# Audio tower: larger early-tile phase, later expert decision, re-spread routing-table arithmetic and re-timed row, weight and table loads on the sync queue

A Trainium2 kernel in raw Bass, reviewed for correctness before it was run.

## The reference

~~~python
import numpy as np
import jax
import jax.numpy as jnp
def _softmax(x, axis=-1):
    return jax.nn.softmax(x, axis=axis)
def _gelu(x):
    return jax.nn.gelu(x, approximate=True)
def _silu(x):
    return jax.nn.silu(x)
def _sigmoid(x):
    return jax.nn.sigmoid(x)
def _layernorm(x, axis=-1, eps=1e-5):
    m = jnp.mean(x, axis=axis, keepdims=True)
    v = jnp.var(x, axis=axis, keepdims=True)
    return (x - m) / jnp.sqrt(v + eps)
def _scatter_add(tgt, idx, src, axis=0):
    return tgt.at[idx].add(src)
def _segment_sum(src, seg, n):
    return jax.ops.segment_sum(src, seg, n)
kernel_name = 'mk_audio_tower_d1_tok_audfeat256_c0a4a2'
def setup_inputs(seed: int = 0):
    np.random.seed(seed)
    _w = jnp.asarray
    def _rec_inputs():
        import jax
        import jax.numpy as jnp
        _rk = jax.random.key(seed)
        x = (-0.000392918 + 0.999932 * jax.random.normal(jax.random.fold_in(_rk, 1), (128, 1000, 16), jnp.float32))
        return x
    x = _rec_inputs()
    def _L0_tok_setup():
        import jax, jax.numpy as jnp
        import numpy as np
        PATCH = 16
        STRIDE = 8
        EPS = 1e-05
        key = jax.random.key(seed)
        k1, k2, k3 = jax.random.split(key, 3)
        B, S, F, D = (128, 8192, 16, 256)
        in_dim = F * PATCH
        x = jax.random.normal(k1, (B, S, F), dtype=jnp.float32)
        bound = 1.0 / np.sqrt(in_dim)
        W = jax.random.uniform(k2, (D, in_dim), minval=-bound, maxval=bound, dtype=jnp.float32)
        b = jax.random.uniform(k3, (D,), minval=-bound, maxval=bound, dtype=jnp.float32)
        gamma = jnp.ones((D,), dtype=jnp.float32)
        beta = jnp.zeros((D,), dtype=jnp.float32)
        return {'x': x, 'W': W, 'b': b, 'gamma': gamma, 'beta': beta}
    _L0_tok_all = _L0_tok_setup()
    _L0_tok_in = {k: v for k, v in _L0_tok_all.items() if k in ('W', 'b', 'gamma', 'beta', )}
    del _L0_tok_all
    def _L0_attn_setup():
        import jax, jax.numpy as jnp
        import numpy as np
        B, N, D = (4, 4096, 256)
        key = jax.random.key(seed)
        ks = jax.random.split(key, 7)
        def xavier(k, shape):
            fan_in, fan_out = (shape[1], shape[0])
            a = jnp.sqrt(6.0 / (fan_in + fan_out))
            return jax.random.uniform(k, shape, jnp.float32, -a, a)
        return {'x': jax.random.normal(ks[0], (B, N, D), jnp.float32), 'Wq': xavier(ks[1], (D, D)), 'bq': jnp.zeros((D,), jnp.float32), 'Wk': xavier(ks[2], (D, D)), 'bk': jnp.zeros((D,), jnp.float32), 'Wv': xavier(ks[3], (D, D)), 'bv': jnp.zeros((D,), jnp.float32), 'scale': jnp.asarray([jnp.sqrt(jnp.float32(D))])}
    _L0_attn_all = _L0_attn_setup()
    _L0_attn_in = {k: v for k, v in _L0_attn_all.items() if k in ('Wq', 'bq', 'Wk', 'bk', 'Wv', 'bv', 'scale', )}
    del _L0_attn_all
    def _L0_ffn_setup():
        import jax, jax.numpy as jnp
        import numpy as np
        E, D, H, TOP_K = (6, 256, 256, 2)
        ROUTER_H = D // 2
        key = jax.random.key(seed)
        ks = jax.random.split(key, 12)
        s = 1.0 / np.sqrt(D)
        sh = 1.0 / np.sqrt(H)
        sr = 1.0 / np.sqrt(ROUTER_H)
        return {'features': jax.random.normal(ks[0], (8, 4096, D), dtype=jnp.float32), 'router_w1': jax.random.uniform(ks[1], (D, ROUTER_H), jnp.float32, -s, s), 'router_b1': jnp.zeros((ROUTER_H,), jnp.float32), 'router_w2': jax.random.uniform(ks[2], (ROUTER_H, E), jnp.float32, -sr, sr), 'router_b2': jnp.zeros((E,), jnp.float32), 'expert_w1': jax.random.uniform(ks[3], (E, D, H), jnp.float32, -s, s), 'expert_b1': jnp.zeros((E, H), jnp.float32), 'expert_w2': jax.random.uniform(ks[4], (E, H, H), jnp.float32, -sh, sh), 'expert_b2': jnp.zeros((E, H), jnp.float32), 'expert_w3': jax.random.uniform(ks[5], (E, H, D), jnp.float32, -sh, sh), 'expert_b3': jnp.zeros((E, D), jnp.float32)}
    _L0_ffn_all = _L0_ffn_setup()
    _L0_ffn_in = {k: v for k, v in _L0_ffn_all.items() if k in ('router_w1', 'router_b1', 'router_w2', 'router_b2', 'expert_w1', 'expert_b1', 'expert_w2', 'expert_b2', 'expert_w3', 'expert_b3', )}
    del _L0_ffn_all
    return {
        "x": x,
        "L0_tok_W": _L0_tok_in["W"],
        "L0_tok_b": _L0_tok_in["b"],
        "L0_tok_gamma": _L0_tok_in["gamma"],
        "L0_tok_beta": _L0_tok_in["beta"],
        "L0_attn_Wq": _L0_attn_in["Wq"],
        "L0_attn_bq": _L0_attn_in["bq"],
        "L0_attn_Wk": _L0_attn_in["Wk"],
        "L0_attn_bk": _L0_attn_in["bk"],
        "L0_attn_Wv": _L0_attn_in["Wv"],
        "L0_attn_bv": _L0_attn_in["bv"],
        "L0_attn_scale": _L0_attn_in["scale"],
        "L0_ffn_router_w1": _L0_ffn_in["router_w1"],
        "L0_ffn_router_b1": _L0_ffn_in["router_b1"],
        "L0_ffn_router_w2": _L0_ffn_in["router_w2"],
        "L0_ffn_router_b2": _L0_ffn_in["router_b2"],
        "L0_ffn_expert_w1": _L0_ffn_in["expert_w1"],
        "L0_ffn_expert_b1": _L0_ffn_in["expert_b1"],
        "L0_ffn_expert_w2": _L0_ffn_in["expert_w2"],
        "L0_ffn_expert_b2": _L0_ffn_in["expert_b2"],
        "L0_ffn_expert_w3": _L0_ffn_in["expert_w3"],
        "L0_ffn_expert_b3": _L0_ffn_in["expert_b3"],
    }
def reference(x, L0_tok_W, L0_tok_b, L0_tok_gamma, L0_tok_beta, L0_attn_Wq, L0_attn_bq, L0_attn_Wk, L0_attn_bk, L0_attn_Wv, L0_attn_bv, L0_attn_scale, L0_ffn_router_w1, L0_ffn_router_b1, L0_ffn_router_w2, L0_ffn_router_b2, L0_ffn_expert_w1, L0_ffn_expert_b1, L0_ffn_expert_w2, L0_ffn_expert_b2, L0_ffn_expert_w3, L0_ffn_expert_b3):
    import jax
    import jax.numpy as jnp
    def _L0_tok_ref(x, W, b, gamma, beta):
        import jax, jax.numpy as jnp
        import numpy as np
        PATCH = 16
        STRIDE = 8
        EPS = 1e-05
        B, S, F = x.shape
        starts = jnp.arange(0, S - PATCH + 1, STRIDE)
        idx = starts[:, None] + jnp.arange(PATCH)[None, :]
        patches = x[:, idx, :].reshape(B, idx.shape[0], PATCH * F)
        y = jnp.einsum('bpi,di->bpd', patches, W) + b
        mu = jnp.mean(y, axis=-1, keepdims=True)
        var = jnp.mean(jnp.square(y - mu), axis=-1, keepdims=True)
        return (y - mu) * jax.lax.rsqrt(var + EPS) * gamma + beta
    def _L0_attn_ref(x, Wq, bq, Wk, bk, Wv, bv, scale):
        import jax, jax.numpy as jnp
        import numpy as np
        B, N, D = (4, 4096, 256)
        q = jnp.einsum('bnd,ed->bne', x, Wq) + bq
        k = jnp.einsum('bnd,ed->bne', x, Wk) + bk
        v = jnp.einsum('bnd,ed->bne', x, Wv) + bv
        scores = jnp.einsum('bqd,bkd->bqk', q, k) / scale[0]
        attn = jax.nn.softmax(scores, axis=-1)
        out = jnp.einsum('bqk,bkd->bqd', attn, v)
        return out
    def _L0_ffn_ref(features, router_w1, router_b1, router_w2, router_b2, expert_w1, expert_b1, expert_w2, expert_b2, expert_w3, expert_b3):
        import jax, jax.numpy as jnp
        import numpy as np
        E, D, H, TOP_K = (6, 256, 256, 2)
        ROUTER_H = D // 2
        rh = jax.nn.relu(features @ router_w1 + router_b1)
        expert_logits = jax.nn.softmax(rh @ router_w2 + router_b2, axis=-1)
        top_w, top_i = jax.lax.top_k(expert_logits, TOP_K)
        routing_weights = jax.nn.softmax(top_w, axis=-1)
        h1 = jax.nn.relu(jnp.einsum('bsd,edh->bseh', features, expert_w1) + expert_b1)
        h2 = jax.nn.relu(jnp.einsum('bseh,ehf->bsef', h1, expert_w2) + expert_b2)
        expert_out = jnp.einsum('bsef,efo->bseo', h2, expert_w3) + expert_b3
        sel = jnp.take_along_axis(expert_out, top_i[:, :, :, None], axis=2)
        combined = jnp.sum(sel * routing_weights[..., None], axis=2)
        return combined
    h = _L0_tok_ref(x, L0_tok_W, L0_tok_b, L0_tok_gamma, L0_tok_beta)
    h = h + _L0_attn_ref(_layernorm(h, axis=-1), L0_attn_Wq, L0_attn_bq, L0_attn_Wk, L0_attn_bk, L0_attn_Wv, L0_attn_bv, L0_attn_scale)
    h = h + _L0_ffn_ref(_layernorm(h, axis=-1), L0_ffn_router_w1, L0_ffn_router_b1, L0_ffn_router_w2, L0_ffn_router_b2, L0_ffn_expert_w1, L0_ffn_expert_b1, L0_ffn_expert_w2, L0_ffn_expert_b2, L0_ffn_expert_w3, L0_ffn_expert_b3)
    return h
_drawn_inputs = setup_inputs
def setup_inputs(seed=0):
    import zlib
    import numpy as np
    out = dict(_drawn_inputs(seed))
    spreads = {'L0_tok_gamma': (1.0, 0.2),
     'L0_tok_beta': (0.0, 0.1),
     'L0_attn_bq': (0.0, 0.457),
     'L0_attn_bk': (0.0, 0.8),
     'L0_attn_bv': (0.0, 0.1),
     'L0_ffn_router_b1': (0.0, 0.1),
     'L0_ffn_router_b2': (0.0, 0.1),
     'L0_ffn_expert_b1': (0.0, 0.722),
     'L0_ffn_expert_b2': (0.0, 0.31),
     'L0_ffn_expert_b3': (0.0, 0.1)}
    factors = {}
    for name, (base, spread) in spreads.items():
        noise = np.random.default_rng([zlib.crc32(name.encode()), seed]).standard_normal(out[name].shape)
        drawn = base * np.exp(spread * noise) if base else spread * noise
        out[name] = jnp.asarray(drawn.astype(out[name].dtype))
    for name, factor in factors.items():
        out[name] = (out[name] * factor).astype(out[name].dtype)
    return out
~~~

## The kernel before

This version passed the check below.

Parts that the change does not touch are left out, as marked.

~~~python
from collections import namedtuple
from contextlib import ExitStack
import numpy as np
import concourse.bass as bass
from concourse import mybir
F32 = mybir.dt.float32
F32R = mybir.dt.float32r
BF16 = mybir.dt.bfloat16
I32 = mybir.dt.int32
U32 = mybir.dt.uint32
ALU = mybir.AluOpType
ACT = mybir.ActivationFunctionType
AX_X = mybir.AxisListType.X
P = 128
BATCH, SEQ, FEAT = 128, 1000, 16
PATCH, STRIDE = 16, 8
TOK = (SEQ - PATCH) // STRIDE + 1
ROWS_X = SEQ * FEAT // P
D = 256
DC = D // P
NE, TOPK = 6, 2
E8 = 8
EPS = 1e-5
GB = 4
G = BATCH // GB
GT = GB * TOK
NTOK = BATCH * TOK
DEPTH = 5
RING = 3
SENT = 4
KEPT = 4
TILE = 512
TB = TILE // P
HALF = TILE // 2
HB = HALF // P
REGION = NTOK + TILE
NT = (-(-NTOK * TOPK // HALF) - NE) // 2
NH = (NTOK * TOPK + NE * (HALF - 1)) // HALF - 2 * NT
REC = D + E8 + 1
SLOTS = 4
WSLOTS = 2
EARLY = 6
DECIDE = 19
NCHUNK = NE * 3 * DC
FIRST_CHUNKS = 4
assert 3 * FIRST_CHUNKS + G - 2 * FIRST_CHUNKS == NCHUNK
SMALL = 2 * DC + D + E8
LN1_N, AV_N, TOPK_N, POS_N = 15, 14, 23, 4
ADDED = 16 * TB
HALF_ADDED = 16 * HB
SPARE = -(-(NH + 2 * NT - NTOK * TOPK // HALF) * HALF // TILE)
YO = 4
TAILS = 8
ROW, EXPERT, NEW_W, NEW_SMALL, ADD_AT, COLS = range(6)
PADS_AT, TABLE_AT = 1, 20
NORMS = 3
HROW, HEXPERT, HOLD, HOLD_ODD, FOLLOW, HCOLS = range(6)
HALVES_AT = 27
FIRST_HALF, HALF_STEP = 18, 4
HALF_RING = 2
DRAIN = G + 1
Piece = namedtuple("Piece", "q half n blocks")
AFTER = [FIRST_HALF + HALF_STEP * k for k in range(NH)]
assert AFTER[-1] == NT - 1 and FIRST_HALF % 2 == 0 and HALF_STEP % 2 == 0
ORDER = []
for big in range(NT):
    ORDER.append(Piece(len(ORDER), False, big, TB))
    if big in AFTER:
        ORDER.append(Piece(len(ORDER), True, AFTER.index(big), HB))
BIG = [t for t in ORDER if not t.half]
HALVES = [t for t in ORDER if t.half]
assert (DECIDE + 1) * GT * TOPK > NE * (EARLY * TILE - 1)
def wait(eng, sem, value):
    if value <= 0:
        return
    eng.wait_ge(sem, value)
# ... lines 77 to 79 left out
def audio_tower(nc, x, tok_w, tok_b, tok_gamma, tok_beta, wq, bq, wk, bk, wv, bv, scale,
                rw1, rb1, rw2, rb2, eweights, esmall, out):
    with ExitStack() as ctx:
        def sb(name, shape, dt=F32):
            return ctx.enter_context(nc.sbuf_tensor(name, shape, dt))
        def sem(name):
            return ctx.enter_context(nc.semaphore(name))
        banks = [ctx.enter_context(nc.psum_tensor(f"bank{i}", [P, 512], F32)) for i in range(8)]
        rows_dram = nc.dram_tensor("expert_rows", [NE * REGION + SPARE * TILE, REC], F32, kind="Internal").ap()
        split_dram = nc.dram_tensor("split_weights", [NCHUNK, P, 2 * D], F32, kind="Internal").ap()
        tab_dram = nc.dram_tensor("tile_table", [NT, COLS], I32, kind="Internal").ap()
        half_dram = nc.dram_tensor("half_table", [NH, HCOLS], I32, kind="Internal").ap()
# ... lines 92 to 109 left out
        h = sb("h", [P, KEPT, GB, D])
        rec = sb("rec", [P, SENT, GB, REC])
        stats = sb("stats", [P, 3, GB, 6])
        mv = sb("mv", [P, 3, GB, 2])
# ... lines 114 to 129 left out
        rowf = sb("rowf", [P, GB, TOPK])
        row_i = sb("row_i", [P, SENT, GB, TOPK], I32)
        raw_w = sb("raw_w", [P, RING, D])
        half_w = sb("half_w", [P, RING, 2, D], F32R)
# ... lines 134 to 144 left out
        t_row, t_new, t_seq, t_exp = sb("t_row", [P, 1]), sb("t_new", [P, 1]), sb("t_seq", [P, 2]), sb("t_exp", [P, SLOTS + 1])
        t_cols, t_coli = sb("t_cols", [P, COLS]), sb("t_coli", [P, COLS], I32)
        pad_at = sb("pad_at", [1, E8], I32)
        tab = sb("tab", [1, NT * COLS], I32)
        tail = sb("tail", [P, TAILS, TB, REC - D])
        u_pairs, u_left, u_cum, u_ge, u_step, u_count = (sb(n, [P, E8]) for n in ("u_pairs", "u_left", "u_cum", "u_ge", "u_step", "u_count"))
# ... lines 151 to 161 left out
        half_sb = sb("half_sb", [P, 3, DC, 2, D], F32R)
        w_sb = [sb(f"w_sb{i}", [P, 3, DC, 2, D], F32R) for i in range(WSLOTS)]
        small = sb("small", [P, SLOTS, SMALL])
        xg = sb("xg", [P, SLOTS, TB, REC])
        with ExitStack() as part_a:
            def sba(name, shape, dt=F32):
                return part_a.enter_context(nc.sbuf_tensor(name, shape, dt))
# ... lines 169 to 192 left out
        S = {n: sem(n) for n in (
# ... lines 194 to 196 left out
            "av_ps", "av", "xn2_ready", "xn2T_ps", "xn2T_sb", "rh_ps", "rh_sb", "logits_ps", "topk", "gate_exp",
            "pos_ps", "pos", "early", "table", "pads_written", "tab_kept", "tab_loaded",
            "txT_ps", "tx_act", "tx_lo", "h1_ps", "h1_v", "h1_split", "h2_ps", "h2_v", "h2_split",
            "tail_kept", "y_ps", "y_dve", "y_gated", "dve_passed", "pool_passed", "sp_passed",
# ... lines 201 to 211 left out
        N_TOK_BIAS = 16 * 2
        N_CONST = 16 * 13
# ... lines 214 to 239 left out
        def fetched(t):
            return 16 * max(1, (t - EARLY) // WSLOTS + 2)
        def landed(t):
            return (t // 2 + 1) * ADDED if t >= 0 else 0
        def gated_up_to(q):
            return sum(t.blocks for t in ORDER[:max(q, 0)])
        def rows_in(t):
# ... lines 247 to 255 left out
        def weights_in(t):
            return half_sb if t.half else w_sb[t.n % WSLOTS]
        def rows_here(eng, t):
            if t.half:
# ... lines 260 to 267 left out
        def layer_here(eng, t, n):
            if t.half:
                eng.wait_ge(half_w_loaded[n], 16 * (t.n + 1))
            else:
                eng.wait_ge(w_loaded[t.n % WSLOTS][n], fetched(t.n))
        def added_before(eng, t, ring):
            if t.half:
                wait(eng, S["half_added"], (t.n + 1 - HALF_RING) * HALF_ADDED)
            else:
                wait(eng, y_added[t.n % 2], landed(t.n - ring))
        def sent_to(slot, groups):
            return 16 * GB * TOPK * len(range(slot, groups, SENT))
        block = ctx.enter_context(nc.Block())
        @block.sync
        def _(sp):
# ... lines 283 to 315 left out
            def step(it, group_of):
# ... lines 317 to 330 left out
                                 ).then_inc(w_stored[n % RING], 16)
                    if n + RING < NCHUNK:
                        load_chunk(n + RING)
                if group_of(2):
                    g, slot, rnd = group_of(2)
                    sp.wait_ge(S["av"], g * AV_N + 1 + GB)
                    sp.dma_start(out[bass.ds(g * GT, GT), :].rearrange("(b p) n -> p b n", p=TOK),
                                 h[0:TOK, g % KEPT, :, :]).then_inc(h2_stored[g % KEPT], 16)
                if it == DEPTH:
                    sp.wait_ge(S["pool_const"], 21)
                if DEPTH <= it < DEPTH + 2 + SPARE:
                    spare_rows(it - DEPTH)
                if DRAIN - 7 <= it < DRAIN - 5:
                    early_rows(it - (DRAIN - 7))
                if DRAIN - 5 <= it < DRAIN - 5 + WSLOTS:
                    early_weights(it - (DRAIN - 5))
                if DRAIN - 3 <= it < DRAIN - 1:
                    early_rows(it - (DRAIN - 3) + 2)
            def early_expert():
                sp.wait_ge(S["early"], 5)
                return sp.value_load(star_i[0:1, 0:1], min_val=0, max_val=NE - 1)
            def early_weights(t):
                for i in range(RING):
                    sp.wait_ge(w_stored[i], 16 * (NCHUNK // RING))
                expert = early_expert()
                for n in range(3):
                    sp.dma_start(w_sb[t][:, n, :, :, :].rearrange("p c b n -> p c (b n)").bitcast(F32),
                                 split_dram[bass.ds(expert * (3 * DC) + n * DC, DC), :, :].rearrange("q p n -> p q n")
                                 ).then_inc(w_loaded[t][n], 16)
            def early_small(t):
                expert = early_expert()
                sp.dma_start(small[:, t % SLOTS, :], esmall[bass.ds(expert, 1), :, :].rearrange("o p n -> (o p) n")
                             ).then_inc(small_loaded[t % SLOTS], 16)
            def early_rows(t):
                for i in range(SENT):
                    sp.wait_ge(scattered[i], sent_to(i, DECIDE + 1))
                sp.wait_ge(S["dummy_cleared"], 16 * (2 + SPARE))
                if t < SLOTS:
# ... lines 369 to 376 left out
            def table_of(t, column, most):
                return sp.value_load(tab[0:1, bass.ds(t * COLS + column, 1)], min_val=0, max_val=most)
            def load_layers(t, layers):
                expert = table_of(t, EXPERT, NE - 1)
                fresh = table_of(t, NEW_W, 1)
                for n in layers:
                    sp.dma_start(w_sb[t % WSLOTS][:, n, :, :, :].rearrange("p c b n -> p c (b n)").bitcast(F32),
                                 split_dram[bass.ds(expert * (3 * DC) + n * DC, DC), :, :].rearrange("q p n -> p q n"),
                                 cond=fresh != 0).then_inc(w_loaded[t % WSLOTS][n], 16)
            def load_small(t):
                if t < EARLY:
                    early_small(t)
                    return
                expert = table_of(t, EXPERT, NE - 1)
                fresh = table_of(t, NEW_SMALL, 1)
                sp.dma_start(small[:, t % SLOTS, :], esmall[bass.ds(expert, 1), :, :].rearrange("o p n -> (o p) n"),
                             cond=fresh != 0).then_inc(small_loaded[t % SLOTS], 16)
            def next_rows(t):
                if t < NT:
                    wait_apart(sp, S["txT_ps"], (BIG[t - SLOTS].q + 1) * 2, S["sp_passed"])
                    wait_apart(sp, S["tail_kept"], (BIG[t - SLOTS].q + 1) * 2, S["sp_passed"])
                    if t < EARLY:
                        early_rows(t)
                    else:
                        load_rows(t % SLOTS, table_of(t, ROW, NE * REGION - TILE))
# ... lines 402 to 425 left out
            def half_loads(t):
                if t == FIRST_HALF - HALF_STEP:
                    sp.wait_ge(S["halves"], HALVES_AT)
                    sp.dma_start(half_dram, u_coli[0:NH, :]).then_inc(S["half_tab_kept"], 16)
                if t == FIRST_HALF - HALF_STEP + 1:
                    sp.wait_ge(S["half_tab_kept"], 16)
                    sp.dma_start(half_tab[:], half_dram.rearrange("(o t) k -> o (t k)", o=1)
                                 ).then_inc(S["half_tab_loaded"], 16)
                if t == FIRST_HALF - HALF_STEP + 2:
                    sp.wait_ge(S["half_tab_loaded"], 16)
                for k in range(NH):
                    since = t - (FIRST_HALF + HALF_STEP * (k - 1))
                    if since == 2:
                        half_rows(k)
                        half_layers(k, (0,))
                    if since == 3:
                        half_layers(k, (1, 2))
            for t in range(SLOTS, EARLY):
                next_rows(t)
            sp.wait_ge(S["table"], PADS_AT)
            for e in range(NE):
                at = sp.value_load(pad_at[0:1, e:e + 1], min_val=0, max_val=NE * REGION)
                sp.dma_start(rows_dram[bass.ds(at, TILE), :].rearrange("(p j) n -> p (j n)", p=P),
                             pad_rows[:].rearrange("p j n -> p (j n)")).then_inc(S["pads_written"], 16)
            for t in range(SLOTS, EARLY):
                wait_apart(sp, S["y_dve"], (BIG[t - SLOTS].q + 1) * 4, S["sp_passed"])
                load_small(t)
            sp.wait_ge(S["table"], TABLE_AT)
            sp.dma_start(tab_dram, t_coli[0:NT, :]).then_inc(S["tab_kept"], 16)
            sp.wait_ge(S["tab_kept"], 16)
            sp.dma_start(tab[:], tab_dram.rearrange("(o t) k -> o (t k)", o=1)).then_inc(S["tab_loaded"], 16)
            sp.wait_ge(S["tab_loaded"], 16)
            for i in range(SENT):
                sp.wait_ge(scattered[i], sent_to(i, G))
            sp.wait_ge(S["pads_written"], 16 * NE)
            next_rows(EARLY)
            for t in range(1, NT):
                q, behind = BIG[t].q, BIG[t - 1].q
                if EARLY <= t + WSLOTS < NT:
                    wait_apart(sp, S["h1_ps"], (q + 1) * 2, S["sp_passed"])
                    load_layers(t + WSLOTS, (0,))
                if t + SLOTS + 1 > EARLY:
                    next_rows(t + SLOTS + 1)
                if EARLY <= t + 1 < NT:
                    wait_apart(sp, S["y_ps"], (behind + 1) * 2, S["sp_passed"])
                    load_layers(t + 1, (2,))
                if EARLY <= t + SLOTS - 1 < NT:
                    wait_apart(sp, S["y_dve"], (behind + 1) * 4, S["sp_passed"])
                    load_small(t + SLOTS - 1)
                if EARLY <= t + WSLOTS < NT:
                    wait_apart(sp, S["h2_ps"], (q + 1) * 2, S["sp_passed"])
                    load_layers(t + WSLOTS, (1,))
                half_loads(t)
            for i in range(2):
                sp.wait_ge(y_added[i], (NT - i + 1) // 2 * ADDED)
            sp.wait_ge(S["half_added"], NH * HALF_ADDED)
        @block.gpsimd
        def _(pool):
            done = S["pool_const"]
# ... lines 485 to 500 left out
            pool.iota(place[:, RING - 1, GB, :], [[REGION, E8]], base=0, channel_multiplier=0,
                      allow_small_or_imprecise_dtypes=True).then_inc(done, 1)
            pool.iota(t_iota[:], [[-1, SLOTS + 1]], base=-EARLY, channel_multiplier=1,
                      allow_small_or_imprecise_dtypes=True).then_inc(done, 1)
            pool.iota(t_base[:], [[REGION, E8]], base=0, channel_multiplier=0,
# ... lines 506 to 524 left out
            def scatter(g, pieces):
                slot = g % SENT
                for n in pieces:
                    j, k = divmod(n, TOPK)
                    pool.indirect_dma_start(
                        rows_dram, bass.IndirectOffsetOnAxis(ap=row_i[0:TOK, slot, j, k:k + 1], axis=0),
                        rec[0:TOK, slot, j, :], None).then_inc(scattered[slot], 16)
            def step(it, group_of):
                xa, x0, x2, x4, x5 = (group_of(s) for s in (-1, 0, 2, 4, 5))
                if x0:
                    g, slot, rnd = x0
                    wait(pool, S["xn1_ready"], g * GB)
                    wait_apart(pool, S["ln1"], g * LN1_N + 2 + 3 * GB, S["pool_passed"])
                    inverse_std(slice(1, 2), S["rstd2"], g)
                if x5:
                    scatter(x5[0], range(5, 8))
                if xa:
                    g, slot, rnd = xa
                    wait_apart(pool, S["squares"], (g + 1) * GB, S["pool_passed"])
                if x2:
                    g, slot, rnd = x2
                    wait(pool, S["xn2_ready"], g * GB)
                    wait_apart(pool, S["av"], g * AV_N + 1 + 3 * GB, S["pool_passed"])
                if xa or x2:
                    inverse_std(slice(0, NORMS, 2) if xa and x2 else slice(0, 1) if xa else slice(2, NORMS),
                                S["rstd13"], it + 1)
                if x4:
                    g, slot, rnd = x4
                    pool.wait_ge(S["pos"], (g + 1) * POS_N)
                    pool.wait_ge(S["topk"], (g + 1) * TOPK_N)
                    wait_apart(pool, S["xn2_ready"], (g + 1) * GB, S["pool_passed"])
                    scatter(g, range(5 if g < G - 1 else GB * TOPK))
            pipeline(step)
# ... lines 558 to 560 left out
            def add_tile(t):
                wait(pool, y_added[t.n % 2], landed(t.n - 2))
                if t.n < EARLY:
                    wait(pool, y_added[(t.n - 1) % 2], landed(t.n - 3))
                else:
                    if t.n == EARLY:
                        pool.wait_ge(S["tab_loaded"], 16)
                    at = pool.value_load(tab[0:1, bass.ds(t.n * COLS + ADD_AT, 1)], min_val=ADDED, max_val=NT * ADDED)
                    wait_apart(pool, y_added[(t.n - 1) % 2], at, S["pool_passed"])
                if t.n - 1 == AFTER[0] or t.n - 2 in AFTER:
                    pool.wait_ge(S["half_added"], sum(a < t.n for a in AFTER) * HALF_ADDED)
                elif t.n - 1 in AFTER:
                    at = half_value(AFTER.index(t.n - 1), FOLLOW)
                    wait_apart(pool, S["half_added"], at, S["pool_passed"])
                add_rows(t, y_added[t.n % 2])
            def half_value(k, column):
                return pool.value_load(half_tab[0:1, bass.ds(k * HCOLS + column, 1)], min_val=HALF_ADDED, max_val=NT * ADDED)
            def add_half(t):
                if t.n == 0:
                    pool.wait_ge(S["half_tab_loaded"], 16)
                even, odd = half_value(t.n, HOLD), half_value(t.n, HOLD_ODD)
                wait_apart(pool, y_added[0], even, S["pool_passed"])
                wait_apart(pool, y_added[1], odd, S["pool_passed"])
                add_rows(t, S["half_added"])
            def add_rows(t, landing):
                for j in range(t.blocks):
                    wait_apart(pool, S["y_gated"], gated_up_to(t.q) + j + 1, S["pool_passed"])
                    pool.indirect_dma_start(
                        out, bass.IndirectOffsetOnAxis(ap=kept_tail(t)[:, j, E8:].bitcast(I32), axis=0),
                        sums_out(t)[:, j, :], None, compute_op=ALU.add).then_inc(landing, 16)
            for t in ORDER:
                if t.half:
                    add_half(t)
                else:
                    add_tile(t)
        @block.tensor
        def _(pe):
            pe.wait_ge(S["pool_const"], 17)
            def product(bank, lhs, rhs, first, last):
                for n, (a, b) in enumerate(((0, 0), (0, 1), (1, 0))):
                    mm = pe.matmul(bank, lhs[a], rhs[b], start=(first and n == 0), stop=(last and n == 2))
                return mm
            one = ones_r[:].bitcast(F32)
# ... lines 604 to 630 left out
            def step(it, group_of):
# ... lines 632 to 643 left out
                if x2:
# ... lines 645 to 651 left out
                    mm.then_inc(S["scores_ps"], 1)
                if it == DRAIN - 2:
                    pe.wait_ge(S["ln1"], (G - 1) * LN1_N + 2)
                    turn(ORDER[0], 6)
                if it == DRAIN - 1:
                    first_layer(ORDER[0], 6)
                if it == DRAIN:
                    second_layer(ORDER[0], 6, S["h1_v"], 1)
                if it == DRAIN + 1:
                    first_layer(ORDER[1], 6)
                if it == DRAIN + 2:
                    second_layer(ORDER[1], 4, S["rh_sb"], G - 1)
                if it == 0:
# ... lines 665 to 685 left out
                if x3:
                    g, slot, rnd = x3
                    for c in range(DC):
# ... lines 689 to 692 left out
                        for j in range(GB):
                            pe.wait_ge(S["xn2_ready"], g * GB + j + 1)
                            mm = pe.transpose(banks[3 + c][:, j * TOK:(j + 1) * TOK],
                                              rec[0:TOK, g % SENT, j, c * P:(c + 1) * P], ident[0:TOK, 0:TOK])
                        mm.then_inc(S["xn2T_ps"], 1)
                if it == 1:
# ... lines 699 to 709 left out
                if x4:
# ... lines 711 to 713 left out
                    W = (GB + 1) * E8
# ... lines 715 to 842 left out
        def _(act):
# ... lines 844 to 856 left out
            def step(it, group_of):
# ... lines 858 to 874 left out
                if x3:
                    g, slot, rnd = x3
                    act.wait_ge(S["av"], (g + 1) * AV_N)
                    act.wait_ge(S["rstd13"], deviations(g + 2))
                    wait(act, scattered[g % SENT], g // SENT * (16 * GB * TOPK))
                    for j in range(GB):
                        act.activation(rec[0:TOK, g % SENT, j, 0:D], h[0:TOK, g % KEPT, j, :], ACT.Identity,
# ... lines 882 to 993 left out
            def gate_rows(t):
                for j in range(t.blocks):
                    act.wait_ge(S["y_dve"], t.q * 4 + 3 + j // (t.blocks // 2))
                    act.activation(sums_out(t)[:, j, :], sums_out(t)[:, j, :], ACT.Identity,
                                   scale=gate_out(t)[:, j:j + 1]).then_inc(S["y_gated"], 1)
            pipeline(step)
            second_values(ORDER[1], 4)
# ... lines 1001 to 1009 left out
        def _(v):
# ... lines 1011 to 1034 left out
            R = slice(0, TOK)
# ... lines 1036 to 1071 left out
            def step(it, group_of):
# ... lines 1073 to 1126 left out
                if x4 and x4[0] == G - 1:
                    v.wait_ge(S["pos"], x4[0] * POS_N + 1)
                    v.tensor_copy(pad_at[:], place[0:1, x4[1], GB, :]).then_inc(S["table"], 1)
                if x4:
                    g, slot, rnd = x4
# ... lines 1132 to 1138 left out
                    v.wait_ge(S["pos"], at + 3)
                    wait(v, scattered[g % SENT], g // SENT * (16 * GB * TOPK))
                    v.tensor_copy(row_i[R, g % SENT, :, :], rowf[R, :, :]).then_inc(S["pos"], 1)
                if x2:
                    g, slot, rnd = x2
# ... lines 1144 to 1163 left out
                if x2:
# ... lines 1165 to 1173 left out
                    statistics(2, lambda j: h[R, g % KEPT, j, :], S["av"], at + 1 + GB, g)
                if it == DRAIN - 1:
                    split(ORDER[0], h1v, h1_hi, h1_lo, S["h1_v"], S["h1_split"])
                if xa:
# ... lines 1178 to 1187 left out
                if it == 0:
# ... lines 1189 to 1191 left out
                    v.tensor_tensor(proj["q"][:, 1, :, :], qk_raw[:], proj["q"][:, 0, :, :].bitcast(F32),
                                    ALU.subtract).then_inc(S["proj_low"], 1)
                if it == DRAIN + 1:
                    split(ORDER[1], h1v, h1_hi, h1_lo, S["h1_v"], S["h1_split"])
                if x3:
                    shifted_logits(*x3)
                if it == DRAIN:
                    rows_low(ORDER[1], 6)
            def shifts(g):
# ... lines 1201 to 1203 left out
            def choose_early(g, slot, rnd):
# ... lines 1205 to 1214 left out
                v.tensor_copy(star_i[R, :], t_star[R, :]).then_inc(s, 1)
                v.tensor_scalar(t_early[R, :], iota8[R, :], t_star[R, 0:1], float(EARLY), ALU.is_equal, ALU.mult
                                ).then_inc(s, 1)
                v.tensor_scalar(t_fix[R, :], t_iota[R, :], 0.0, None, ALU.is_lt).then_inc(s, 1)
# ... lines 1219 to 1270 left out
            def gates(g, slot, rnd):
# ... lines 1272 to 1282 left out
                v.wait_ge(s, at + 21)
                v.tensor_tensor(rec[R, g % SENT, :, D:D + E8], gated[R, :, 0, :], gated[R, :, 1, :], ALU.add
                                ).then_inc(s, 1)
                v.tensor_scalar(rec[R, g % SENT, :, D + E8:REC].bitcast(I32), tokid[R, :].unsqueeze(2), float(g * GT), None,
                                ALU.add).then_inc(s, 1)
            def tile_table_rows():
                s = S["table"]
                ends = place[R, (G - 1) % RING, GB, :]
                v.tensor_tensor(t_nt[R, :], ends, t_base[R, :], ALU.subtract).then_inc(s, 1)
                v.wait_ge(s, 2)
                v.tensor_scalar(t_i[R, :], t_nt[R, :], float(HALF - 1), None, ALU.add).then_inc(s, 1)
                v.wait_ge(s, 3)
                v.tensor_scalar(t_ti[R, :], t_i[R, :], TILE.bit_length() - 1, None, ALU.arith_shift_right).then_inc(s, 1)
                v.wait_ge(s, 4)
                v.tensor_copy(t_nt[R, :], t_ti[R, :]).then_inc(s, 1)
                v.wait_ge(s, 5)
                v.wait_ge(S["early"], 14)
                v.tensor_tensor(t_nt[R, :], t_nt[R, :], t_early[R, :], ALU.subtract).then_inc(s, 1)
                v.wait_ge(s, 6)
                v.tensor_tensor_scan(t_cum[R, :], t_nt[R, :], t_zero[R, :], 0.0, ALU.add, ALU.add).then_inc(s, 1)
                v.scalar_tensor_tensor(out=t_delta[R, 0:NE], in0=t_nt[R, 0:NE], scalar=-float(TILE), in1=t_start[R, 0:NE],
                                       op0=ALU.mult, op1=ALU.add).then_inc(s, 1)
                v.wait_ge(s, 7)
                v.tensor_tensor(t_ge[R, :, :], t_iota[R, :].unsqueeze(2).to_broadcast([TOK, SLOTS + 1, E8]),
                                t_cum[R, :].unsqueeze(1).to_broadcast([TOK, SLOTS + 1, E8]), ALU.is_ge).then_inc(s, 1)
                v.wait_ge(s, 9)
                v.tensor_tensor(t_prod[R, 0:NE], t_ge[R, 0, 0:NE], t_delta[R, 0:NE], ALU.mult).then_inc(s, 1)
                v.wait_ge(s, 10)
                v.tensor_reduce(t_row[R, :], t_prod[R, 0:NE], AX_X, ALU.add).then_inc(s, 1)
            def tile_table_experts():
                s = S["table"]
                v.wait_ge(s, 11)
                v.tensor_tensor(t_cols[R, ROW:ROW + 1], t_row[R, :], t_first[R, :], ALU.add).then_inc(s, 1)
                v.tensor_reduce(t_exp[R, :], t_ge[R, :, 0:NE - 1], AX_X, ALU.add).then_inc(s, 1)
                v.wait_ge(s, 13)
                v.tensor_tensor(t_exp[R, :], t_exp[R, :], t_fix[R, :], ALU.add).then_inc(s, 1)
                v.wait_ge(s, 14)
                v.tensor_copy(t_cols[R, EXPERT:EXPERT + 1], t_exp[R, 0:1]).then_inc(s, 1)
                v.tensor_tensor(t_cols[R, NEW_W:NEW_SMALL + 1], t_exp[R, WSLOTS:SLOTS + 1:SLOTS - WSLOTS],
                                t_exp[R, 0:1].to_broadcast([TOK, 2]), ALU.not_equal).then_inc(s, 1)
                v.tensor_tensor(t_seq[R, :], t_exp[R, 0:2], t_ge[R, 0:2, NE - 1], ALU.add).then_inc(s, 1)
                v.wait_ge(s, 17)
                v.tensor_tensor(t_new[R, :], t_seq[R, 0:1], t_seq[R, 1:2], ALU.not_equal).then_inc(s, 1)
                v.wait_ge(s, 18)
                v.scalar_tensor_tensor(out=t_cols[R, ADD_AT:ADD_AT + 1], in0=t_new[R, :], scalar=float(ADDED),
                                       in1=t_half[R, :], op0=ALU.mult, op1=ALU.add).then_inc(s, 1)
                v.wait_ge(s, 19)
                v.tensor_copy(t_coli[R, :], t_cols[R, :]).then_inc(s, 1)
            def half_table():
                s = S["halves"]
                v.tensor_tensor(u_pairs[R, :], t_nt[R, :], t_cum[R, :], ALU.subtract).then_inc(s, 1)
                v.tensor_scalar(u_halves[R, :], t_i[R, :], HALF.bit_length() - 1, None, ALU.arith_shift_right).then_inc(s, 1)
                v.tensor_scalar(u_at[R, :], t_iota[R, 0:1], float(EARLY), float(HALF), ALU.add, ALU.mult).then_inc(s, 1)
                for i in range(2):
                    v.tensor_scalar(u_next[R, i:i + 1], t_iota[R, 0:1], float(HALF_STEP),
                                    float((HALF_STEP - 1) * EARLY + FIRST_HALF + i), ALU.mult, ALU.add).then_inc(S["near"], 1)
                v.wait_ge(S["near"], 2)
                v.wait_ge(s, 1)
                v.tensor_scalar(u_pairs[R, :], u_pairs[R, :], float(NT - EARLY), 0.0, ALU.add, ALU.max).then_inc(s, 1)
                v.wait_ge(s, 2)
                v.tensor_copy(u_count[R, :], u_halves[R, :]).then_inc(s, 1)
                v.wait_ge(s, 4)
                v.tensor_tensor(u_pairs[R, :], u_pairs[R, :], t_nt[R, :], ALU.min).then_inc(s, 1)
                v.wait_ge(s, 6)
                v.tensor_tensor(u_pairs[R, :], u_pairs[R, :], t_early[R, :], ALU.add).then_inc(s, 1)
                v.wait_ge(s, 7)
                v.scalar_tensor_tensor(out=u_left[R, :], in0=u_pairs[R, :], scalar=-2.0, in1=u_count[R, :],
                                       op0=ALU.mult, op1=ALU.add).then_inc(s, 1)
                v.tensor_tensor(u_step[R, 0:NE], u_pairs[R, 1:NE + 1], u_pairs[R, 0:NE], ALU.subtract).then_inc(s, 1)
                v.scalar_tensor_tensor(out=u_at[R, :], in0=u_pairs[R, 0:1], scalar=float(TILE), in1=u_at[R, :],
                                       op0=ALU.mult, op1=ALU.add).then_inc(s, 1)
                v.wait_ge(s, 8)
                v.tensor_tensor_scan(u_cum[R, :], u_left[R, :], t_zero[R, :], -float(EARLY), ALU.add, ALU.add).then_inc(s, 1)
                v.wait_ge(s, 9)
                v.tensor_scalar(u_step[R, 0:NE], u_step[R, 0:NE], float(TILE), float(REGION), ALU.mult, ALU.add
                                ).then_inc(s, 1)
                v.wait_ge(s, 12)
                v.scalar_tensor_tensor(out=u_step[R, 0:NE], in0=u_left[R, 0:NE], scalar=-float(HALF), in1=u_step[R, 0:NE],
                                       op0=ALU.mult, op1=ALU.add).then_inc(s, 1)
                v.wait_ge(s, 11)
                v.tensor_tensor(u_ge[R, 0:NE], t_iota[R, 0:1].to_broadcast([TOK, NE]), u_cum[R, 0:NE], ALU.is_ge
                                ).then_inc(s, 1)
                v.wait_ge(s, 14)
                v.tensor_reduce(u_cols[R, HEXPERT:HEXPERT + 1], u_ge[R, 0:NE - 1], AX_X, ALU.add).then_inc(s, 1)
                v.tensor_tensor(u_step[R, 0:NE], u_step[R, 0:NE], u_ge[R, 0:NE], ALU.mult).then_inc(s, 1)
                v.wait_ge(s, 16)
                v.tensor_reduce(u_row[R, :], u_step[R, 0:NE], AX_X, ALU.add).then_inc(s, 1)
                v.wait_ge(s, 17)
                v.tensor_tensor(u_cols[R, HROW:HROW + 1], u_row[R, :], u_at[R, :], ALU.add).then_inc(s, 1)
                v.tensor_tensor(u_near[R, :, :], u_next[R, :].unsqueeze(2).to_broadcast([TOK, 2, NE - 1]),
                                t_cum[R, 0:NE - 1].unsqueeze(1).to_broadcast([TOK, 2, NE - 1]), ALU.is_ge).then_inc(s, 1)
                v.wait_ge(s, 19)
                v.tensor_reduce(u_hold[R, :], u_near[R, :, :], AX_X, ALU.add).then_inc(s, 1)
                v.wait_ge(s, 20)
                v.tensor_tensor(u_hold[R, :], u_hold[R, :], u_cols[R, HEXPERT:HEXPERT + 1].to_broadcast([TOK, 2]),
                                ALU.not_equal).then_inc(s, 1)
                v.tensor_scalar(u_cols[R, FOLLOW:FOLLOW + 1], t_iota[R, 0:1], float(EARLY), float(HALF_ADDED), ALU.add, ALU.mult
                                ).then_inc(s, 1)
                v.tensor_scalar(u_cols[R, HOLD:HOLD + 1], t_iota[R, 0:1], float(HALF_STEP // 2 * ADDED),
                                float((HALF_STEP // 2 * EARLY + FIRST_HALF // 2) * ADDED), ALU.mult, ALU.add).then_inc(s, 1)
                v.wait_ge(s, 23)
                v.scalar_tensor_tensor(out=u_cols[R, FOLLOW:FOLLOW + 1], in0=u_hold[R, 1:2], scalar=float(HALF_ADDED),
# ... lines 1385 to 1411 left out
            def rows_out(t):
                at, each = t.q * 4, t.blocks // 2
                gates_of = half_gsel[:] if t.half else gsel[:]
                wait(v, S["y_gated"], gated_up_to(t.q - 1))
                added_before(v, t, YO)
                small_here(v, t)
# ... lines 1418 to 1428 left out
            pipeline(step)
            rows_out(ORDER[0])
            split(ORDER[1], h2v, h2_hi, h2_lo, S["h2_v"], S["h2_split"])
            for t in ORDER[2:]:
                split(t, h1v, h1_hi, h1_lo, S["h1_v"], S["h1_split"])
                if t.q + 1 < len(ORDER):
                    rows_low(ORDER[t.q + 1], 2 if t.q == 2 else 0)
                rows_out(ORDER[t.q - 1])
                split(t, h2v, h2_hi, h2_lo, S["h2_v"], S["h2_split"])
                if t.q == 2:
                    tile_table_rows()
                if t.q == 3:
                    tile_table_experts()
                if t.q == 4:
                    half_table()
            rows_out(ORDER[-1])
def kernel(**inputs):
    import concourse.bacc as bacc
    from concourse.bass_utils import run_bass_kernel_spmd as run
    a = {k: np.asarray(v) for k, v in inputs.items()}
    def columns(v):
        return np.moveaxis(v.reshape(*v.shape[:-1], DC, P), -1, -2)
    onehot = np.broadcast_to(np.eye(NE, E8, dtype=np.float32)[:, None, :], (NE, P, E8))
    small = np.concatenate([columns(a["L0_ffn_expert_b1"]), columns(a["L0_ffn_expert_b2"]),
                            np.broadcast_to(a["L0_ffn_expert_b3"][:, None, :], (NE, P, D)), onehot], axis=2)
    arrays = {
        "x": a["x"].reshape(BATCH * ROWS_X, P).T,
        "tok_w": a["L0_tok_W"].T, "tok_b": a["L0_tok_b"][None], "tok_gamma": a["L0_tok_gamma"][None],
# ... lines 1457 to 1467 left out
    for name, v in arrays.items():
        v = np.ascontiguousarray(v)
        feeds[f"in_{name}"] = v
        args.append(nc.dram_tensor(f"in_{name}", v.shape, mybir.dt.from_np(v.dtype), kind="ExternalInput").ap())
    out = nc.dram_tensor("out", [NTOK + 2 * TILE, D], F32, kind="ExternalOutput").ap()
# ... lines 1473 to 1476 left out
~~~

## The change

The change raises the number of tiles that run on the pre-chosen expert from six to eight and moves the choice to group 24, so the matmul stream has more work while the routing tables are computed. The tile table and half table are cut into smaller Vector pieces spread over more tiles. The sync queue's table load moves into the main tile loop, and its early weight and row loads are rearranged near the drain. The half tiles start at tile 14, and the Pool engine waits once per tile before its accumulating scatters.

~~~diff
--- before.py
+++ after.py
@@ -38,10 +38,10 @@
 NH = (NTOK * TOPK + NE * (HALF - 1)) // HALF - 2 * NT
 REC = D + E8 + 1
 SLOTS = 4
 WSLOTS = 2
-EARLY = 6
-DECIDE = 19
+EARLY = 8
+DECIDE = 24
 NCHUNK = NE * 3 * DC
 FIRST_CHUNKS = 4
 assert 3 * FIRST_CHUNKS + G - 2 * FIRST_CHUNKS == NCHUNK
 SMALL = 2 * DC + D + E8
@@ -55,14 +55,14 @@
 PADS_AT, TABLE_AT = 1, 20
 NORMS = 3
 HROW, HEXPERT, HOLD, HOLD_ODD, FOLLOW, HCOLS = range(6)
 HALVES_AT = 27
-FIRST_HALF, HALF_STEP = 18, 4
+FIRST_HALF, HALF_STEP = 14, 4
 HALF_RING = 2
 DRAIN = G + 1
 Piece = namedtuple("Piece", "q half n blocks")
 AFTER = [FIRST_HALF + HALF_STEP * k for k in range(NH)]
-assert AFTER[-1] == NT - 1 and FIRST_HALF % 2 == 0 and HALF_STEP % 2 == 0
+assert AFTER[-1] + 2 < NT and FIRST_HALF % 2 == 0 and HALF_STEP % 2 == 0
 ORDER = []
 for big in range(NT):
     ORDER.append(Piece(len(ORDER), False, big, TB))
     if big in AFTER:
@@ -339,14 +339,18 @@
                 if it == DEPTH:
                     sp.wait_ge(S["pool_const"], 21)
                 if DEPTH <= it < DEPTH + 2 + SPARE:
                     spare_rows(it - DEPTH)
-                if DRAIN - 7 <= it < DRAIN - 5:
-                    early_rows(it - (DRAIN - 7))
-                if DRAIN - 5 <= it < DRAIN - 5 + WSLOTS:
-                    early_weights(it - (DRAIN - 5))
-                if DRAIN - 3 <= it < DRAIN - 1:
-                    early_rows(it - (DRAIN - 3) + 2)
+                if it == DRAIN - 4:
+                    early_weights(0)
+                if it == DRAIN - 3:
+                    early_rows(0)
+                    early_rows(1)
+                if it == DRAIN - 2:
+                    early_weights(1)
+                    early_rows(2)
+                if it == DRAIN - 1:
+                    early_rows(3)
             def early_expert():
                 sp.wait_ge(S["early"], 5)
                 return sp.value_load(star_i[0:1, 0:1], min_val=0, max_val=NE - 1)
             def early_weights(t):
@@ -439,38 +443,43 @@
                         half_rows(k)
                         half_layers(k, (0,))
                     if since == 3:
                         half_layers(k, (1, 2))
-            for t in range(SLOTS, EARLY):
+            for t in range(SLOTS, SLOTS + 2):
                 next_rows(t)
             sp.wait_ge(S["table"], PADS_AT)
             for e in range(NE):
                 at = sp.value_load(pad_at[0:1, e:e + 1], min_val=0, max_val=NE * REGION)
                 sp.dma_start(rows_dram[bass.ds(at, TILE), :].rearrange("(p j) n -> p (j n)", p=P),
                              pad_rows[:].rearrange("p j n -> p (j n)")).then_inc(S["pads_written"], 16)
-            for t in range(SLOTS, EARLY):
+            for t in range(SLOTS, SLOTS + 1):
                 wait_apart(sp, S["y_dve"], (BIG[t - SLOTS].q + 1) * 4, S["sp_passed"])
                 load_small(t)
-            sp.wait_ge(S["table"], TABLE_AT)
-            sp.dma_start(tab_dram, t_coli[0:NT, :]).then_inc(S["tab_kept"], 16)
-            sp.wait_ge(S["tab_kept"], 16)
-            sp.dma_start(tab[:], tab_dram.rearrange("(o t) k -> o (t k)", o=1)).then_inc(S["tab_loaded"], 16)
-            sp.wait_ge(S["tab_loaded"], 16)
-            for i in range(SENT):
-                sp.wait_ge(scattered[i], sent_to(i, G))
-            sp.wait_ge(S["pads_written"], 16 * NE)
-            next_rows(EARLY)
+            def load_table():
+                sp.wait_ge(S["table"], TABLE_AT)
+                sp.dma_start(tab_dram, t_coli[0:NT, :]).then_inc(S["tab_kept"], 16)
+                sp.wait_ge(S["tab_kept"], 16)
+                sp.dma_start(tab[:], tab_dram.rearrange("(o t) k -> o (t k)", o=1)).then_inc(S["tab_loaded"], 16)
+                sp.wait_ge(S["tab_loaded"], 16)
+                for i in range(SENT):
+                    sp.wait_ge(scattered[i], sent_to(i, G))
+                sp.wait_ge(S["pads_written"], 16 * NE)
             for t in range(1, NT):
                 q, behind = BIG[t].q, BIG[t - 1].q
                 if EARLY <= t + WSLOTS < NT:
                     wait_apart(sp, S["h1_ps"], (q + 1) * 2, S["sp_passed"])
                     load_layers(t + WSLOTS, (0,))
-                if t + SLOTS + 1 > EARLY:
+                if t + SLOTS < EARLY:
+                    next_rows(t + SLOTS + 1)
+                if t + SLOTS == EARLY:
+                    load_table()
+                    next_rows(EARLY)
+                if t + SLOTS >= EARLY:
                     next_rows(t + SLOTS + 1)
                 if EARLY <= t + 1 < NT:
                     wait_apart(sp, S["y_ps"], (behind + 1) * 2, S["sp_passed"])
                     load_layers(t + 1, (2,))
-                if EARLY <= t + SLOTS - 1 < NT:
+                if SLOTS < t + SLOTS - 1 < NT:
                     wait_apart(sp, S["y_dve"], (behind + 1) * 4, S["sp_passed"])
                     load_small(t + SLOTS - 1)
                 if EARLY <= t + WSLOTS < NT:
                     wait_apart(sp, S["h2_ps"], (q + 1) * 2, S["sp_passed"])
@@ -582,10 +591,10 @@
                 wait_apart(pool, y_added[0], even, S["pool_passed"])
                 wait_apart(pool, y_added[1], odd, S["pool_passed"])
                 add_rows(t, S["half_added"])
             def add_rows(t, landing):
+                wait_apart(pool, S["y_gated"], gated_up_to(t.q + 1), S["pool_passed"])
                 for j in range(t.blocks):
-                    wait_apart(pool, S["y_gated"], gated_up_to(t.q) + j + 1, S["pool_passed"])
                     pool.indirect_dma_start(
                         out, bass.IndirectOffsetOnAxis(ap=kept_tail(t)[:, j, E8:].bitcast(I32), axis=0),
                         sums_out(t)[:, j, :], None, compute_op=ALU.add).then_inc(landing, 16)
             for t in ORDER:
@@ -1294,8 +1303,10 @@
                 v.wait_ge(s, 3)
                 v.tensor_scalar(t_ti[R, :], t_i[R, :], TILE.bit_length() - 1, None, ALU.arith_shift_right).then_inc(s, 1)
                 v.wait_ge(s, 4)
                 v.tensor_copy(t_nt[R, :], t_ti[R, :]).then_inc(s, 1)
+            def tile_table_ends():
+                s = S["table"]
                 v.wait_ge(s, 5)
                 v.wait_ge(S["early"], 14)
                 v.tensor_tensor(t_nt[R, :], t_nt[R, :], t_early[R, :], ALU.subtract).then_inc(s, 1)
                 v.wait_ge(s, 6)
@@ -1319,8 +1330,10 @@
                 v.wait_ge(s, 14)
                 v.tensor_copy(t_cols[R, EXPERT:EXPERT + 1], t_exp[R, 0:1]).then_inc(s, 1)
                 v.tensor_tensor(t_cols[R, NEW_W:NEW_SMALL + 1], t_exp[R, WSLOTS:SLOTS + 1:SLOTS - WSLOTS],
                                 t_exp[R, 0:1].to_broadcast([TOK, 2]), ALU.not_equal).then_inc(s, 1)
+            def tile_table_order():
+                s = S["table"]
                 v.tensor_tensor(t_seq[R, :], t_exp[R, 0:2], t_ge[R, 0:2, NE - 1], ALU.add).then_inc(s, 1)
                 v.wait_ge(s, 17)
                 v.tensor_tensor(t_new[R, :], t_seq[R, 0:1], t_seq[R, 1:2], ALU.not_equal).then_inc(s, 1)
                 v.wait_ge(s, 18)
@@ -1344,8 +1357,10 @@
                 v.wait_ge(s, 4)
                 v.tensor_tensor(u_pairs[R, :], u_pairs[R, :], t_nt[R, :], ALU.min).then_inc(s, 1)
                 v.wait_ge(s, 6)
                 v.tensor_tensor(u_pairs[R, :], u_pairs[R, :], t_early[R, :], ALU.add).then_inc(s, 1)
+            def half_table_experts():
+                s = S["halves"]
                 v.wait_ge(s, 7)
                 v.scalar_tensor_tensor(out=u_left[R, :], in0=u_pairs[R, :], scalar=-2.0, in1=u_count[R, :],
                                        op0=ALU.mult, op1=ALU.add).then_inc(s, 1)
                 v.tensor_tensor(u_step[R, 0:NE], u_pairs[R, 1:NE + 1], u_pairs[R, 0:NE], ALU.subtract).then_inc(s, 1)
@@ -1366,8 +1381,10 @@
                 v.tensor_reduce(u_cols[R, HEXPERT:HEXPERT + 1], u_ge[R, 0:NE - 1], AX_X, ALU.add).then_inc(s, 1)
                 v.tensor_tensor(u_step[R, 0:NE], u_step[R, 0:NE], u_ge[R, 0:NE], ALU.mult).then_inc(s, 1)
                 v.wait_ge(s, 16)
                 v.tensor_reduce(u_row[R, :], u_step[R, 0:NE], AX_X, ALU.add).then_inc(s, 1)
+            def half_table_waits():
+                s = S["halves"]
                 v.wait_ge(s, 17)
                 v.tensor_tensor(u_cols[R, HROW:HROW + 1], u_row[R, :], u_at[R, :], ALU.add).then_inc(s, 1)
                 v.tensor_tensor(u_near[R, :, :], u_next[R, :].unsqueeze(2).to_broadcast([TOK, 2, NE - 1]),
                                 t_cum[R, 0:NE - 1].unsqueeze(1).to_broadcast([TOK, 2, NE - 1]), ALU.is_ge).then_inc(s, 1)
@@ -1437,11 +1454,19 @@
                 split(t, h2v, h2_hi, h2_lo, S["h2_v"], S["h2_split"])
                 if t.q == 2:
                     tile_table_rows()
                 if t.q == 3:
+                    tile_table_ends()
+                if t.q == 4:
                     tile_table_experts()
-                if t.q == 4:
+                if t.q == 5:
+                    tile_table_order()
+                if t.q == 6:
                     half_table()
+                if t.q == 7:
+                    half_table_experts()
+                if t.q == 8:
+                    half_table_waits()
             rows_out(ORDER[-1])
 def kernel(**inputs):
     import concourse.bacc as bacc
     from concourse.bass_utils import run_bass_kernel_spmd as run
~~~

## The check

The check is the build for the chip, then a run in the instruction-level simulator with its race detector on. The run must end, and the outputs must be finite and agree with the reference within bounds. The ways it can end:

A. it passes
B. a data race: two accesses to the same memory (SBUF, PSUM or DRAM) that nothing orders, a PSUM bank conflict among them
C. a semaphore race: a wait that different increments can meet, or an increment or clear that is not ordered with a wait and can change what the wait sees
D. deadlock or hang: instructions wait on each other for ever, whether the build finds the cycle, the simulator stops, or the run times out
E. NaN or inf turns up in an output or on the way
F. wrong values: finite, but they differ from the reference by more than the check allows
G. a read of memory that was never written or still holds another tile's data, or an access out of bounds
H. the build refuses the kernel: no space, an operand or instruction that the hardware rules do not allow, or a check of the builder such as low-precision accumulation
I. the chip stops the program with an error

## The review, before the run

Constants: TOK = 124, NTOK = 15872, NT = 59, NH = 11, SPARE = 3, G = 32, DRAIN = 33. `AFTER` is now 14, 18, ..., 54, and 54 + 2 < 59 holds. The pigeonhole assert holds: 25·496·2 = 24800 > 6·4095 = 24570, so some expert owns eight full tiles when group 24 is done.

**Row loads on the sync queue (least trust).** `next_rows(t)` takes `early_rows(t)` for `t < EARLY`. Otherwise it runs `load_rows(t % SLOTS, table_of(t, ROW, ...))`, and `table_of` is a `value_load` from `tab`. The only write of `tab` is the DMA inside `load_table()`. With EARLY = 8 and SLOTS = 4:
- Before the loop: `next_rows(4)` and `next_rows(5)`.
- t = 1: 5 < 8, so `next_rows(6)`, an early tile.
- t = 2: 6 < 8, so `next_rows(7)`, an early tile.
- t = 3: `t + SLOTS < EARLY` is 7 < 8, so `next_rows(8)` runs. Tile 8 is not early, so it reads `tab[0, 8*COLS + ROW]`, word 48.
- t = 4: `load_table()` runs, then `next_rows(EARLY)` requests tile 8 again, then `next_rows(9)`.

The t = 3 call precedes `load_table()` in the same in-order stream. Its two waits concern `txT_ps` and `tail_kept` for tile 4, and neither implies a loaded table. `tab` has never been written there, so the simulator holds its NaN fill. As an int32 that pattern lies outside `min_val=0, max_val=NE*REGION - TILE`, so the offset is invalid even if the read itself is allowed. The guard needs `t + SLOTS + 1 < EARLY`.

The old code requested each tile once: 4, 5, then `next_rows(EARLY)` = 6 after the table, then 7 from t = 2. The new code also issues tile 8 twice into `xg` slot 0. That would add an extra completion to the slot and an unordered second write, but both come after the bad read.

**Is t = 3 reached?** Tiles 4 to 7 need only early rows and early smalls. `load_small(4)` is before the loop; 5 and 6 come at t = 2 and 3, behind `y_dve` of tiles 1 and 2. No wait before t = 3 depends on the table, so no earlier stall is visible.

**Drain schedule.** Group 24 reaches stage 4 at it = 28 and finishes scattering at it = 29. `early_weights(0)` at it = 29 waits for `early` ≥ 5 and all chunk stores. The chunks appear to end around it = 27. The `out` store of group 27 precedes that wait, so `h` slots are not starved. Rows 0 and 1 at it = 30 precede the turn at 31. `sent_to(i, 25)` gives 7 groups in slot 0 and 6 elsewhere. ScalarE waits for the slot's previous scatter before rewriting `rec`, so later increments cannot stand in for earlier ones.

**Weights.** `fetched(t)` is 16 for t ≤ 7 and 32 for 8 and 9. `load_layers` issues each layer of each tile ≥ 8 exactly once, from t = 6 or 7, after `load_table()`. Safe.

**Smalls.** 4 before the loop, then t + 3 from t = 2: once each. The first table use is tile 8 at t = 5. Safe.

**Vector pieces.** The splits keep instruction order and thresholds. `tile_table_order` follows the wait for 14 and ends at count 20 after q = 5, which does not depend on the sync queue passing t = 4. `half_table_waits` runs at q = 8, before the sync queue asks for HALVES at t = 10. Safe.

**Half tiles.** `u_next` gives (p−8)·4 + 24 + 14 + i = 4p + 6 + i, which is tile 14 + 4p less 8. Consistent.

**Pool adds.** `gated_up_to(t.q + 1)` covers all blocks of the tile, which is stronger than the old per-block wait. Safe.

PSUM use and numerics are unchanged in the shown parts.

Chances: A 4%, B 5%, C 2%, D 6%, E 1%, F 3%, G 75%, H 1%, I 3%.

Forecast: G

## The result

The version read memory that it had not written, or went out of bounds.

~~~text
RuntimeError: Attempt to read data for sbuf tensor tab (id: 96) accessed memory that's uninitialized
~~~

## The repair

A later version passed the same check. Against the failing version:

~~~diff
--- before.py
+++ after.py
@@ -462,19 +462,19 @@
                 sp.wait_ge(S["tab_loaded"], 16)
                 for i in range(SENT):
                     sp.wait_ge(scattered[i], sent_to(i, G))
                 sp.wait_ge(S["pads_written"], 16 * NE)
             for t in range(1, NT):
                 q, behind = BIG[t].q, BIG[t - 1].q
                 if EARLY <= t + WSLOTS < NT:
                     wait_apart(sp, S["h1_ps"], (q + 1) * 2, S["sp_passed"])
                     load_layers(t + WSLOTS, (0,))
-                if t + SLOTS < EARLY:
+                if t + SLOTS + 1 < EARLY:
                     next_rows(t + SLOTS + 1)
                 if t + SLOTS == EARLY:
                     load_table()
                     next_rows(EARLY)
                 if t + SLOTS >= EARLY:
                     next_rows(t + SLOTS + 1)
                 if EARLY <= t + 1 < NT:
                     wait_apart(sp, S["y_ps"], (behind + 1) * 2, S["sp_passed"])
                     load_layers(t + 1, (2,))
~~~

## Why

The fault is the guard on the early row loads in the sync queue's tile loop:

`if t + SLOTS < EARLY:` followed by `next_rows(t + SLOTS + 1)`

The guard tests `t + SLOTS`, but the call asks for the tile one further on. `next_rows` chooses its path by the tile it is given. Below `EARLY` it calls `early_rows(t)`. Otherwise it calls `load_rows(t % SLOTS, table_of(t, ROW, NE * REGION - TILE))`, and `table_of` is a `value_load` from `tab`.

With `EARLY = 8` and `SLOTS = 4` the trips are:
- t = 1: 5 < 8, so `next_rows(6)` takes the early path.
- t = 2: 6 < 8, so `next_rows(7)` takes the early path.
- t = 3: 7 < 8, so `next_rows(8)` takes the table path. It reads `tab` at word 8·5 + 0 = 40, since `COLS` is 5 and `ROW` is 0.
- t = 4: `t + SLOTS == EARLY`, so `load_table()` runs.

The only write of `tab` in the code shown is the DMA inside `load_table()`, one trip later in the same instruction stream. Before its read, `next_rows(8)` waits only on `txT_ps` and `tail_kept` for tile 4. Neither says anything about `tab`. The read therefore finds bytes that nothing has written, which is the tool's message: "sbuf tensor tab (id: 96) accessed memory that's uninitialized".

The other uses of `tab` shown come later or are guarded. `load_small` first uses the table at t = 5, and `load_layers` at t = 6. Pool waits for `tab_loaded` at `t.n == EARLY`.

The guard is off by one for any `EARLY` of at least `SLOTS + 2`, because the loop's trip `EARLY - SLOTS - 1` then asks for tile `EARLY`. The earlier version did not have the problem. It loaded the table before the loop, called `next_rows(EARLY)` there, and used `t + SLOTS + 1 > EARLY` inside, so its first request in the loop was tile 7.

The repair changes one line, to `if t + SLOTS + 1 < EARLY:`. Tiles 6 and 7 are still requested at t = 1 and t = 2, and t = 3 requests no rows. At t = 4 the table is loaded, `sp.wait_ge(S["tab_loaded"], 16)` passes, and only then are tiles 8 and 9 requested. This is a cure, because every read of `tab` shown on the sync queue now follows that wait in program order. It also removes a second defect: tile 8 would have been requested twice, at t = 3 and at t = 4, both into slot 0.

The repair touches nothing else. The values of `EARLY` and `DECIDE`, the moved half tiles, the split Vector functions, the drain schedule and the single Pool wait per tile all stand in the passing version.

The message names the tensor but not the instruction. That it is the t = 3 read follows from the trip count and from the one-line repair. What the double load of tile 8 would have done by itself was not run.

## On a chip

Very likely harmful. By the code, the sync engine would take a row offset for tile 8 from whatever `tab` held, and then load tile 8 again into the same slot; the Trainium skill's page "DMA: Bandwidth & Descriptors" says DMAs on one queue need not complete in order, so wrong rows could remain or be consumed. Nothing shown tells what unwritten SBUF holds on a chip or what it does with an offset outside `min_val` and `max_val`.

## The review in hindsight

The review was right, and the deciding step was expanding the new loop trip by trip with real numbers: "t = 3: `t + SLOTS < EARLY` is 7 < 8, so `next_rows(8)` runs." It then followed the argument into `next_rows`, saw that tile 8 takes the table path, and placed the only write of `tab` at t = 4 in the same in-order stream. The guard it proposed, `t + SLOTS + 1 < EARLY`, is the repair word for word. Its word 48 was a slip: `COLS` is 5, so the word is 40; nothing in the argument rests on it.

It also checked that nothing stalls before that trip, which is what separated G from D.

Its remark about the NaN fill read as an int32 was not needed, since the simulator refused the read itself. Its remark on the second load of tile 8 is sound by the calls, but the extra completion depends on the body of `load_rows`, which is left out above, and was not run.

## What to carry to other kernels

When a one-time load moves from before a loop into one of its trips, list the trips around that point with real numbers and check each call that reads the loaded data. Where a guard tests one index and the call uses another, such as `t + SLOTS` against `t + SLOTS + 1`, work out the last trip the guard admits. Check also that each item is requested exactly once across the branches, since the same off-by-one can give a read too early and a duplicate load.
